# Re-pacing of the slot-table scatter, earlier first-weight splitting, and a deeper GELU ring with reordered final-phase stages

A Trainium2 kernel in raw Bass, reviewed for correctness before it was run.

## The reference

~~~python
import numpy as np
import jax
import jax.numpy as jnp
def _softmax(x, axis=-1):
    return jax.nn.softmax(x, axis=axis)
def _gelu(x):
    return jax.nn.gelu(x, approximate=True)
def _silu(x):
    return jax.nn.silu(x)
def _sigmoid(x):
    return jax.nn.sigmoid(x)
def _layernorm(x, axis=-1, eps=1e-05):
    m = jnp.mean(x, axis=axis, keepdims=True)
    v = jnp.var(x, axis=axis, keepdims=True)
    return (x - m) / jnp.sqrt(v + eps)
def _scatter_add(tgt, idx, src, axis=0):
    return tgt.at[idx].add(src)
def _segment_sum(src, seg, n):
    return jax.ops.segment_sum(src, seg, n)
kernel_name = 'mk_gnn_ffn_d1_gnn_r32_d356f4'
def setup_inputs(seed: int=0):
    np.random.seed(seed)
    _w = jnp.asarray
    def _rec_inputs():
        import jax
        import jax.numpy as jnp
        _gk = jax.random.key(seed)
        x = -0.0002117 + 1 * jax.random.normal(jax.random.fold_in(_gk, 1), (10000, 512), jnp.float32)
        src = jax.random.randint(jax.random.fold_in(_gk, 2), (10000,), 0, 10000, jnp.int32)
        dst = jnp.minimum((10000 * jax.random.uniform(jax.random.fold_in(_gk, 3), (10000,)) ** 2.0).astype(jnp.int32), 9999)
        _o = jnp.argsort(dst, stable=True)
        src = src[_o]
        dst = dst[_o]
        return (x, src, dst)
    x, src, dst = _rec_inputs()
    def _L0_gnn_setup():
        import jax, jax.numpy as jnp
        import numpy as np
        N_NODES = 50000
        N_EDGES = 25000
        D = 512
        N_LAYERS = 3
        EPS = 1e-12
        key = jax.random.key(seed)
        ks = jax.random.split(key, 6)
        x = jax.random.normal(ks[0], (N_NODES, D), dtype=jnp.float32)
        src = jax.random.randint(ks[1], (N_EDGES,), 0, N_NODES, dtype=jnp.int64)
        dst = jax.random.randint(ks[2], (N_EDGES,), 0, N_NODES, dtype=jnp.int64)
        scale = 1.0 / np.sqrt(D)
        W_self = jax.random.normal(ks[3], (N_LAYERS, D, D), dtype=jnp.float32) * scale
        W_neigh = jax.random.normal(ks[4], (N_LAYERS, D, D), dtype=jnp.float32) * scale
        b = jax.random.normal(ks[5], (N_LAYERS, D), dtype=jnp.float32) * 0.01
        return {'x': x, 'src': src, 'dst': dst, 'W_self': W_self, 'W_neigh': W_neigh, 'b': b}
    _L0_gnn_all = _L0_gnn_setup()
    _L0_gnn_in = {k: v for k, v in _L0_gnn_all.items() if k in ('W_self', 'W_neigh', 'b')}
    del _L0_gnn_all
    def _L0_ffn_setup():
        import jax, jax.numpy as jnp
        import numpy as np
        EPS = 1e-05
        TOP_K = 2
        def layer_norm(x, g, b):
            m = x.mean(-1, keepdims=True)
            v = ((x - m) ** 2).mean(-1, keepdims=True)
            return (x - m) / jnp.sqrt(v + EPS) * g + b
        key = jax.random.key(seed)
        ks = jax.random.split(key, 8)
        B, S, D, E, H = (8, 512, 512, 8, 64)
        x = jax.random.normal(ks[0], (B, S, D), dtype=jnp.float32)
        Wg = jax.random.normal(ks[1], (D, E), dtype=jnp.float32) * 0.02
        W1 = jax.random.normal(ks[2], (E, D, H), dtype=jnp.float32) * 0.02
        b1 = jnp.zeros((E, H), dtype=jnp.float32)
        W2 = jax.random.normal(ks[3], (E, H, D), dtype=jnp.float32) * 0.02
        b2 = jnp.zeros((E, D), dtype=jnp.float32)
        ln_g = jnp.ones((D,), dtype=jnp.float32)
        ln_b = jnp.zeros((D,), dtype=jnp.float32)
        out_g = jnp.ones((D,), dtype=jnp.float32)
        out_b = jnp.zeros((D,), dtype=jnp.float32)
        return {'x': x, 'Wg': Wg, 'W1': W1, 'b1': b1, 'W2': W2, 'b2': b2, 'ln_g': ln_g, 'ln_b': ln_b, 'out_g': out_g, 'out_b': out_b}
    _L0_ffn_all = _L0_ffn_setup()
    _L0_ffn_in = {k: v for k, v in _L0_ffn_all.items() if k in ('Wg', 'W1', 'b1', 'W2', 'b2', 'ln_g', 'ln_b', 'out_g', 'out_b')}
    del _L0_ffn_all
    return {'x': x, 'src': src, 'dst': dst, 'L0_gnn_W_self': _L0_gnn_in['W_self'], 'L0_gnn_W_neigh': _L0_gnn_in['W_neigh'], 'L0_gnn_b': _L0_gnn_in['b'], 'L0_ffn_Wg': _L0_ffn_in['Wg'], 'L0_ffn_W1': _L0_ffn_in['W1'], 'L0_ffn_b1': _L0_ffn_in['b1'], 'L0_ffn_W2': _L0_ffn_in['W2'], 'L0_ffn_b2': _L0_ffn_in['b2'], 'L0_ffn_ln_g': _L0_ffn_in['ln_g'], 'L0_ffn_ln_b': _L0_ffn_in['ln_b'], 'L0_ffn_out_g': _L0_ffn_in['out_g'], 'L0_ffn_out_b': _L0_ffn_in['out_b']}
def reference(x, src, dst, L0_gnn_W_self, L0_gnn_W_neigh, L0_gnn_b, L0_ffn_Wg, L0_ffn_W1, L0_ffn_b1, L0_ffn_W2, L0_ffn_b2, L0_ffn_ln_g, L0_ffn_ln_b, L0_ffn_out_g, L0_ffn_out_b):
    import jax
    import jax.numpy as jnp
    def _L0_gnn_ref(x, src, dst, W_self, W_neigh, b):
        import jax, jax.numpy as jnp
        import numpy as np
        N_NODES = 50000
        N_EDGES = 25000
        D = 512
        N_LAYERS = 3
        EPS = 1e-12
        n = x.shape[0]
        deg = jax.ops.segment_sum(jnp.ones_like(dst, dtype=x.dtype), dst, num_segments=n)
        deg = jnp.maximum(deg, 1.0)[:, None]
        h = x
        for l in range(N_LAYERS):
            h_neigh = jax.ops.segment_sum(h[src], dst, num_segments=n) / deg
            rst = h @ W_self[l] + h_neigh @ W_neigh[l] + b[l]
            rst = jax.nn.relu(rst)
            nrm = jnp.sqrt(jnp.sum(rst * rst, axis=-1, keepdims=True))
            h = rst / jnp.maximum(nrm, EPS)
        return h
    def _L0_ffn_ref(x, Wg, W1, b1, W2, b2, ln_g, ln_b, out_g, out_b):
        import jax, jax.numpy as jnp
        import numpy as np
        EPS = 1e-05
        TOP_K = 2
        def layer_norm(x, g, b):
            m = x.mean(-1, keepdims=True)
            v = ((x - m) ** 2).mean(-1, keepdims=True)
            return (x - m) / jnp.sqrt(v + EPS) * g + b
        xn = layer_norm(x, ln_g, ln_b)
        logits = jnp.einsum('bsd,de->bse', xn, Wg)
        probs = jax.nn.softmax(logits, axis=-1)
        top_p, top_i = jax.lax.top_k(probs, TOP_K)
        conf = top_p / top_p.sum(-1, keepdims=True)
        h = jax.nn.gelu(jnp.einsum('bsd,edh->bseh', xn, W1) + b1)
        o = jnp.einsum('bseh,ehd->bsed', h, W2) + b2
        sel = jnp.take_along_axis(o, top_i[..., None], axis=2)
        combined = jnp.einsum('bskd,bsk->bsd', sel, conf)
        return layer_norm(x + combined, out_g, out_b)
    x = x + _L0_gnn_ref(_layernorm(x, axis=-1), src, dst, L0_gnn_W_self, L0_gnn_W_neigh, L0_gnn_b)
    x = x + _L0_ffn_ref(_layernorm(x, axis=-1)[None], L0_ffn_Wg, L0_ffn_W1, L0_ffn_b1, L0_ffn_W2, L0_ffn_b2, L0_ffn_ln_g, L0_ffn_ln_b, L0_ffn_out_g, L0_ffn_out_b)[0]
    return x
_drawn_inputs = setup_inputs
def setup_inputs(seed=0):
    import zlib
    import numpy as np
    out = dict(_drawn_inputs(seed))
    spreads = {'L0_ffn_b1': (0.0, 0.8),
     'L0_ffn_b2': (0.0, 0.1),
     'L0_ffn_ln_g': (1.0, 0.6),
     'L0_ffn_ln_b': (0.0, 0.607),
     'L0_ffn_out_g': (1.0, 0.2),
     'L0_ffn_out_b': (0.0, 0.1)}
    factors = {'L0_gnn_b': 4.567, 'L0_ffn_W1': 3.699, 'L0_ffn_W2': 3.44}
    for name, (base, spread) in spreads.items():
        noise = np.random.default_rng([zlib.crc32(name.encode()), seed]).standard_normal(out[name].shape)
        drawn = base * np.exp(spread * noise) if base else spread * noise
        out[name] = jnp.asarray(drawn.astype(out[name].dtype))
    for name, factor in factors.items():
        out[name] = (out[name] * factor).astype(out[name].dtype)
    return out
~~~

## The kernel before

This version passed the check below.

Parts that the change does not touch are left out, as marked.

~~~python
from contextlib import ExitStack
import concourse.bass as bass
from concourse import mybir
ALU = mybir.AluOpType
ACT = mybir.ActivationFunctionType
AX = mybir.AxisListType
F32 = mybir.dt.float32
F16 = mybir.dt.float16
BF16 = mybir.dt.bfloat16
I32 = mybir.dt.int32
U32 = mybir.dt.uint32
P = 128
N = 10000
E = 10000
D = 512
KC = D // P
LAYERS = 3
EXPERTS = 8
HIDDEN = 64
EPT = P - 1
T = -(-E // EPT)
TN = -(-N // P)
NLAST = N - (TN - 1) * P
NP_, NF = 80, N // 80
SLOTS = T * P
N_FIRST = 2
STEP_GATE = 26
STEP_EDGES = 4
STEP_INFO = STEP_EDGES + 20
STEP_SLOTS = 28
STEP_SCATTER = 48
STEP_TABLES = 71
NODES_A_STEP = 7
X_RING = 4
def WSTEP(m):
    return 2 + 4 * (m - N_FIRST) + (m == 6)
GRING = 4
BIG = float(1 << 20)
LN_EPS = 1e-5
CARRY = 2.0 ** 14
WUP = 2.0 ** 12
LN_UP = 2.0 ** 10
H_UP = 2.0 ** 14
FF_UP = 2.0 ** 5
CONF_UP = 2.0 ** 6
W2_MOST = 2.0 ** 18
GROUP = 4
HT_RING = 8
X2_RING = 16
Y_LN, Y_H = 2.0 ** 8, 2.0 ** 13
ROOT_D = 22.63
class Tile:
    def __init__(self, t, run=0):
        self.t, self.run = t, run
    def __add__(self, n):
        return Tile(self.t + n, self.run)
    @property
    def n(self):
        return self.t + self.run * T
    @property
    def own(self):
        return Tile(self.t)
    def slot(self, ring):
        return self.t % ring
    @property
    def group(self):
        return self.t // GROUP
    @property
    def place(self):
        return self.t % GROUP
    @property
    def ends_group(self):
        return self.place == GROUP - 1 or self.t == T - 1
    def landed(self, ring):
        before = self.run * ((T + ring - 1 - self.t % ring) // ring)
        return 16 * (self.t // ring + 1 + before)
def run_steps(tiles, stages, begin, end, run=0):
    for step in range(begin, end):
        for off, f in stages:
            if 0 <= step + off < tiles:
                f(Tile(step + off, run))
def run_tiles(tiles, stages, run=0):
    offs = [o for o, _ in stages]
    run_steps(tiles, stages, -max(max(offs), 0), tiles - min(min(offs), 0), run)
def run_plan(tiles, stages, jobs, windows=()):
    offs = [o for o, _ in stages]
    begin, end = -max(max(offs), 0), tiles - min(min(offs), 0)
    cuts = sorted({begin, end} | {j[0] for j in jobs} | {e for w in windows for e in w[:2]})
    for a, b in zip(cuts, cuts[1:]):
        for at, f, arg in jobs:
            if at == a:
                f() if arg is None else f(arg)
        run_steps(tiles, stages + [(0, f) for x, y, f in windows if x <= a and b <= y], a, b)
def after(eng, sem, n):
    if n > 0:
        eng.wait_ge(sem, n)
class NaturalSems:
    def __init__(self, sem):
        self.x = [sem(f"p0_x{i}") for i in range(X_RING)]
# ... lines 100 to 181 left out
def build(nc, x, src, dst, W_self, W_neigh, b, Wg, W1, b1, W2, b2, ln_g, ln_b, out_g, out_b, out):
    with ExitStack() as ctx:
        def sb(name, shape, dt=F32):
            return ctx.enter_context(nc.sbuf_tensor(name, shape, dt))
        def ps(name, shape, dt=F32):
            return ctx.enter_context(nc.psum_tensor(name, shape, dt))
        def sem(name):
            return ctx.enter_context(nc.semaphore(name))
        def dram(name, shape, dt):
            return nc.dram_tensor(name, shape, dt)
# ... lines 192 to 196 left out
        NAMES = ["n0", "s0", "n1", "s1", "n2", "s2", "w1", "w2"]
        WT = {n: sb(f"w_{n}", [P, 2, KC, D], F16) for n in NAMES}
# ... lines 199 to 250 left out
        G = [sb(f"G{i}", [P, 2 * D], F16) for i in range(2)]
# ... lines 252 to 254 left out
        X = [sb(f"X{i}", [P, D]) for i in range(2)]
        R = [sb(f"R{i}", [P, D]) for i in range(2)]
        RR = [sb(f"RR{i}", [P, D]) for i in range(2)]
        junk = sb("junk", [P, D])
        HH = [sb(f"HH{i}", [P, 2, D], F16) for i in range(2)]
        HT = [sb(f"HT{i}", [P, 2, KC, P], F16) for i in range(2)]
        YB = [sb(f"YB{i}", [P, 2 * D], F16) for i in range(2)]
        SB = [sb(f"SB{i}", [P, D]) for i in range(2)]
# ... lines 263 to 303 left out
        s_tables = sem("s_tables")
        def view(at, parts, n, dt=F32):
            v = area[0:parts, at:at + n]
            return v if dt is F32 else v.bitcast(dt)
# ... lines 308 to 319 left out
        NB = 0
# ... lines 321 to 332 left out
        M_OF = {"n0": (W_neigh, 0), "s0": (W_self, 0), "n1": (W_neigh, 1), "s1": (W_self, 1),
                "n2": (W_neigh, 2), "s2": (W_self, 2)}
        C = {n: i for i, n in enumerate(NAMES)}
        CG, CB = 8, 9
        FINAL = 10
        ctx.enter_context(nc.allow_non_contiguous_dma(reason="the layernorm's gain and bias, as columns"))
        block = ctx.enter_context(nc.Block())
        slot_sems = SlotSems(sem)
        ph = [NaturalSems(sem), slot_sems, slot_sems, slot_sems]
        f3 = FfnSems(sem)
        XR = [area[:, 16 * D + D * i:16 * D + D * (i + 1)] for i in range(X_RING)]
        def ring(at, n):
            return [area[:, at + D * i:at + D * (i + 1)] for i in range(n)]
        X2 = ring(0, X2_RING)
        XN = ring(16 * D, 2)
        GEL = ring(18 * D, 2)
        Z = ring(20 * D, 2)
        rawf = raw.rearrange("p a c n -> p (a c n)")
        OUT = [rawf[:, D * i:D * (i + 1)] for i in range(2)]
        FH = [rawf[:, D * (2 + i):D * (3 + i)].bitcast(F16).rearrange("p (a n) -> p a n", a=2) for i in range(2)]
        HS = [rawf[:, D * (4 + i):D * (5 + i)] for i in range(2)]
        HTR = []
        for name in ("n0", "s0"):
            flat = WT[name].rearrange("p a c n -> p (a c n)")
            HTR += [flat[:, 2 * D * i:2 * D * (i + 1)].rearrange("p (a c n) -> p a c n", a=2, c=KC) for i in range(4)]
        late = WT["n1"].rearrange("p a c n -> p (a c n)").bitcast(F32)
        late_at = [0]
        def lt(n, dt=F32, parts=P):
            at = late_at[0]
            late_at[0] = at + n
            v = late[0:parts, at:at + n]
            return v if dt is F32 else v.bitcast(dt)
        sumx = lt(2 * GROUP).rearrange("p (i t) -> p i t", i=2)
        nmean = lt(2 * GROUP).rearrange("p (i t) -> p i t", i=2)
# ... lines 367 to 382 left out
        WTT = [lt(P // 2, F16) for i in range(4)]
# ... lines 384 to 402 left out
        def _(sp):
# ... lines 404 to 446 left out
            def table_starts():
                sp.wait_ge(s_infoz, 2)
                sp.dma_start(info.rearrange("(p k) two -> p (k two)", p=NP_), zero).then_inc(s_tinit, 16)
                sp.dma_start(table.rearrange("(p k) two -> p k two", p=T), tinit).then_inc(s_tinit, 16)
            def store(t):
                rows = P if not (t.t == TN - 1) else NLAST
# ... lines 453 to 486 left out
            def turn_x(t):
                t = t.own
                i, q = t.slot(2), t.slot(HT_RING)
                sp.wait_ge(f3.xhi, (t + 1).n)
                sp.wait_ge(f3.xlo, (t + 1).n)
                after(sp, f3.down, (t + (1 - HT_RING)).n)
# ... lines 493 to 497 left out
        def _(pool):
# ... lines 499 to 524 left out
            pool.memset(powers[:, :, 1:2], 0.5).then_inc(s_const, 1)
            def columns(index, value, to, limit, rows, i, at, count):
                for k in range(at, at + count):
                    pool.indirect_dma_start(
                        to[:, :], bass.IndirectOffsetOnAxis(ap=index[0:rows, k:k + 1], axis=0),
                        value[0:rows, k, :], None, bounds_check=limit, oob_is_err=False).then_inc(s_sc[i], 16)
            def largest_norm(m):
                pool.wait_ge(s_cmax, m + 1)
# ... lines 533 to 541 left out
            def edge_columns_in():
                pool.wait_ge(s_tinit, 32)
                pool.wait_ge(s_scat_in, 1)
            def info_columns(t):
                g = t + -STEP_EDGES
                i = g.slot(2)
                after(pool, s_sc[i], 64 * (g.t // 2))
                columns(dstT, infoT, info, node_limit, P, i, g.t * 4, 4)
            def info_done():
                for i in range(2):
                    pool.wait_ge(s_sc[i], 640)
                pool.dma_start(nI, info.rearrange("(p k) two -> p k two", p=NP_)).then_inc(s_nload, 16)
            def slot_columns(t):
                g = t + -STEP_SCATTER
                i = t.slot(2)
                pool.wait_ge(s_sc[i], (g + -2).landed(2) * 4 + 640)
                columns(slotT, ndT, table, slot_limit, NF, i, g.t * 4, 4)
            def slot_columns_in():
                pool.wait_ge(s_scat_in, 2)
            def slot_columns_done():
                for i in range(2):
                    pool.wait_ge(s_sc[i], 1280)
                pool.dma_start(tI, table.rearrange("(p k) two -> p k two", p=T)).then_inc(s_tload, 16)
            run_plan(TN, [(4, dev0)],
                     [(WSTEP(m) + 2, largest_norm, m) for m in range(N_FIRST, len(NAMES))]
                     + [(STEP_GATE + 2, largest_norm, CG), (STEP_EDGES, edge_columns_in, None), (STEP_INFO, info_done, None),
                        (STEP_SCATTER, slot_columns_in, None), (STEP_SCATTER + 20, slot_columns_done, None)],
                     [(STEP_EDGES, STEP_INFO, info_columns), (STEP_SCATTER, STEP_SCATTER + 20, slot_columns)])
            pool.wait_ge(s_tables, 1)
            for l in (1, 2, 3):
                s = ph[l]
                last = ph[l - 1]
                tiles = TN if l == 1 else T
                for i in range(2):
                    pool.wait_ge(last.ys[i], (2 if l == 3 else 1) * 16 * ((tiles + 1 - i) // 2))
                    if l == 1:
                        pool.wait_ge(last.s2[i], 16 * ((tiles + 1 - i) // 2))
                def gather(t, s=s, l=l):
                    i = t.slot(GRING)
                    after(pool, s.agg, (t + (1 - GRING)).n)
# ... lines 582 to 584 left out
                def by_node(t, s=s, l=l):
# ... lines 586 to 589 left out
                    else:
                        after(pool, f3.x2, (own + -1).n)
                    to, frm = (Sl[i], Sd0) if l == 1 else (X[i], x)
                    pool.indirect_dma_start(to[:, :], None, frm[:, :],
# ... lines 594 to 624 left out
            def norm3(t):
# ... lines 626 to 628 left out
                after(pool, f3.x2, (o + -1).n)
                pool.tensor_scalar(ssm[:, i:i + 1], ss[:, i:i + 1], 1e-24, None, ALU.max).then_inc(f3.ssf, 1)
                pool.wait_ge(f3.ssf, o.t + 1)
                pool.tensor_tensor(scl[:, i:i + 1], ssm[:, i:i + 1], halfpow[:, 1:2], ALU.pow).then_inc(s.sc, 1)
# ... lines 633 to 656 left out
        def _(act):
# ... lines 658 to 660 left out
            def squares(m):
# ... lines 662 to 667 left out
                if name == "w2":
                    act.wait_ge(s_bload, 16 * 15)
                    act.activation(sqb2[:, :], b2r[0:EXPERTS, :], ACT.Square).then_inc(s_sqb, 1)
            def weight_hi(m):
                act.wait_ge(s_scale, m + 1)
                act.activation(WT[NAMES[m]][:, 0, :, :], raw[:, m % 2, :, :], ACT.Copy, scale=ups[:, m:m + 1]
# ... lines 674 to 687 left out
            def yhi(t, l):
                i = t.slot(2)
                s = ph[l]
                act.wait_ge(s.y, (t + 1).n)
                if t.t >= 2:
                    act.wait_ge(s.ys[i], (t + -2).landed(2))
                k = Y_LN / (WUP * LN_UP) if l == 0 else Y_H / (WUP * H_UP)
                act.activation(YB[i][:, 0:D], psY[i][:, :], ACT.Copy, scale=k).then_inc(s.yhi, 1)
            def turn0(t):
                i = t.slot(2)
                act.wait_ge(s.tr, (t + 1).n)
                after(act, s.sp, (t + -1).n)
                act.activation(HT[i][:, :, :, :], psT[i][:, :, :, :], ACT.Copy).then_inc(s.ht, 1)
            rest = range(N_FIRST, len(NAMES))
            run_plan(TN, [(2, hi0), (0, lambda t: yhi(t, 0)), (1, turn0)],
                     [(-1, weight_hi, 0), (0, weight_hi, 1)] + [(WSTEP(m) + 4, weight_hi, m) for m in rest]
                     + [(WSTEP(m), squares, m) for m in rest] + [(STEP_GATE, gate_squares, None)])
            def carry_hi(t, l):
                s = ph[l]
                i, nxt = t.slot(2), t + 1
                if t.t == T - 1:
                    return
                act.wait_ge(s.agg, (t + 1).n)
                o = nxt.slot(GRING)
                act.wait_ge(s.g[o], nxt.landed(GRING))
                act.activation(G[o][0:1, 0:D], (psA3 if l == 3 else psA)[i][0:1, :], ACT.Copy, scale=1.0 / CARRY
                               ).then_inc(s.chi, 1)
            def relu(t, l):
                s = ph[l]
                i = t.slot(2)
# ... lines 718 to 720 left out
                else:
                    after(act, f3.x2, (t.own + -1).n)
                act.activation(RR[i][:, :], R[i][:, :], ACT.Relu).then_inc(s.rr, 1)
            def hhi(t, l):
# ... lines 725 to 730 left out
            def first_carry(l):
                act.wait_ge(ph[l].g[0], Tile(0, l - 1).landed(GRING))
                act.activation(G[0][0:1, :], G[0][0:1, :], ACT.Copy, scale=0.0).then_inc(ph[l].c0, 1)
            for l in (1, 2):
# ... lines 735 to 737 left out
            first_carry(3)
            def sum_squares3(t):
                i = t.slot(2)
                act.wait_ge(ph[3].rr, (t + 1).n)
                after(act, f3.ssf, (t.own + -1).n)
                act.activation(junk[:, :], RR[i][:, :], ACT.Square, accum_out=ss[:, i:i + 1]).then_inc(ph[3].dv2, 1)
            def x2_deviations(t):
                t = t.own
                i, j = t.group % 2, t.place
                act.wait_ge(f3.mean, (t + 1).n)
                after(act, f3.lnv, t.group - 1)
                act.activation(junk[:, :], X2[t.slot(X2_RING)], ACT.Square, bias=nmean[:, i, j:j + 1],
                               accum_out=ssx[:, i, j:j + 1]).then_inc(f3.dev, 1)
            def xn(t):
                t = t.own
                i, g = t.slot(2), t.group % 2
                act.wait_ge(f3.nb, t.group + 1)
                after(act, f3.xlo, (t + -1).n)
                act.activation(XN[i], X2[t.slot(X2_RING)], ACT.Identity, bias=nbb[:, g, t.place:t.place + 1],
                               scale=pwb[:, g, t.place, 0:1]).then_inc(f3.xn, 1)
            def xhi(t):
                t = t.own
                i = t.slot(2)
                act.wait_ge(f3.xn, (t + 1).n)
                if t.t >= 2:
                    act.wait_ge(f3.ht[(t + -2).slot(HT_RING)], (t + -2).landed(HT_RING))
                act.activation(HH[i][:, 0, :], XN[i], ACT.Copy).then_inc(f3.xhi, 1)
            def gate_tanh(t):
                t = t.own
                if not t.ends_group:
                    return
                g, k = t.group, t.place + 1
                act.wait_ge(f3.gap, g + 1)
                after(act, f3.w48, g - 1)
                act.activation(thb[:, g % 2, 0:k], gapb[:, g % 2, 0:k], ACT.Tanh, scale=0.5).then_inc(f3.th, 1)
            def weights_in(t):
                t = t.own
                i = t.slot(4)
                act.wait_ge(f3.wt, (t + 1).n)
                after(act, f3.down, (t + -3).n)
                act.activation(WTT[i][:, :], psWT[:, 0:P], ACT.Copy).then_inc(f3.wtt, 1)
            def gelu(t):
                t = t.own
                i = t.slot(2)
                act.wait_ge(f3.up, (t + 1).n)
                after(act, f3.hs, (t + -1).n)
                c = C["w1"]
                act.activation(GEL[i], psH[:, :], ACT.Gelu_apprx_tanh, scale=downs[:, c:c + 1]).then_inc(f3.gel, 1)
            def fhi(t):
                t = t.own
                i = t.slot(2)
                act.wait_ge(f3.hs, (t + 1).n)
                after(act, f3.down, (t + -1).n)
                act.activation(FH[i][:, 0, :], HS[i], ACT.Copy).then_inc(f3.fhi, 1)
            run_tiles(T, [(4, lambda t: carry_hi(t, 3)), (-8, fhi), (3, x2_deviations),
                          (4, lambda t: relu(t, 3)), (4, sum_squares3), (-7, weights_in), (-1, xn), (-1, xhi),
                          (-3, gate_tanh), (-7, gelu)], 2)
        @block.vector
        def _(dve):
            n = [0]
            def link(ins):
                n[0] += 1
                ins.then_inc(s_dv, 1)
                dve.wait_ge(s_dv, n[0])
            dve.memset(eDi, -1).then_inc(s_epad, 1)
            dve.memset(eNi, -1).then_inc(s_epad, 1)
            dve.memset(eSi, 0).then_inc(s_epad, 1)
            dve.memset(zero, 0.0).then_inc(s_infoz, 1)
            link(dve.memset(tinit[:, :, 0:1], BIG))
# ... lines 807 to 816 left out
            def scales(c, k):
                dve.wait_ge(s_nrm, k)
                if c == C["w1"]:
                    link(dve.tensor_reduce(small[:, 2:3], b1b[:, :], AX.X, ALU.max, apply_absolute_value=True))
                    link(dve.tensor_scalar(nrm[:, c:c + 1], small[:, 2:3], 1.0 / 32, nrm[:, c:c + 1], ALU.mult, ALU.max))
                bits = nrm[:, c:c + 1].bitcast(U32)
# ... lines 823 to 869 left out
            def bias_columns():
# ... lines 871 to 873 left out
                dve.tensor_scalar(small[:, 0:1], ones[:, 0:1], 1.0, None, ALU.mult).then_inc(s_bm, 1)
            def weight_norm(m):
                dve.wait_ge(s_cn, m + 1)
                link(dve.tensor_reduce(cmax[:, m:m + 1], psA[0][:, :], AX.X, ALU.max))
                dve.tensor_scalar(cmax[:, m:m + 1], cmax[:, m:m + 1], 1e-30, None, ALU.max).then_inc(s_cmax, 1)
            def weight_scale(m):
                scales(m, m + 1).then_inc(s_scale, 1)
            def weight_lo(m):
                dve.wait_ge(s_scale, m + 1)
                dve.wait_ge(s_whi, m + 1)
# ... lines 884 to 902 left out
            def gate_norm():
                dve.wait_ge(s_cn, 9)
                link(dve.tensor_reduce(cmax[:, CG:CG + 1], psA[0][:, 0:EXPERTS], AX.X, ALU.max))
                dve.tensor_scalar(cmax[:, CG:CG + 1], cmax[:, CG:CG + 1], 1e-30, None, ALU.max).then_inc(s_cmax, 1)
            def gate_parts():
                link(scales(CG, 9))
# ... lines 909 to 968 left out
            def stats0(t):
                i = t.slot(X_RING)
                dve.wait_ge(s.x[i], t.landed(X_RING))
                after(dve, s.dv, t.t)
                dve.bn_stats(st6[:, :], XR[i]).then_inc(s.r, 1)
# ... lines 974 to 1005 left out
            def sev(t, l):
# ... lines 1007 to 1009 left out
                if t.t >= 2:
                    dve.wait_ge(s.s2[i], (t + -2).landed(2))
                c = C[f"s{l}"]
                dve.scalar_tensor_tensor(SB[i][:, :], psS[i][:, :], downs[:, c:c + 1], bias[:, l, :],
                                         ALU.mult, ALU.add).then_inc(s.sev, 1)
            def unplaced_nodes():
# ... lines 1016 to 1020 left out
                link(dve.tensor_tensor_scan(nCZ, ones[0:NP_, 0:NF], nZ, 0.0, ALU.mult, ALU.add))
                dve.tensor_copy(small[0:NP_, 5:6], nCZ[:, NF - 1:NF]).then_inc(s_tab, 1)
            def node_ranks():
                dve.wait_ge(s_tabp, 4)
# ... lines 1025 to 1035 left out
            def slots_by_node():
                dve.wait_ge(s_free, NF)
                link(dve.tensor_tensor(nSL, nSL, nR, ALU.add))
                link(dve.tensor_tensor(nSL, nSL, nZ, ALU.mult))
                link(dve.tensor_tensor(nSL, nSL, nI[:, :, 0], ALU.add))
                dve.tensor_scalar(nDG, nI[:, :, 1], 1.0, None, ALU.max).then_inc(s_tab, 1)
            def slots_turned():
                dve.wait_ge(s_tabp, 5)
                link(dve.tensor_copy(slotT[0:NF, :], psA[1][0:NF, 0:NP_]))
                link(dve.tensor_copy(ndT[0:NF, :, 0], psA[1][0:NF, NP_:2 * NP_]))
                dve.tensor_copy(ndT[0:NF, :, 1], psA[1][0:NF, 2 * NP_:3 * NP_]).then_inc(s_scat_in, 1)
            def slot_table_loaded():
                dve.wait_ge(s_tload, 16)
                link(dve.tensor_copy(tA, tI[:, :, 0]))
                dve.tensor_copy(tB, tI[:, :, 1]).then_inc(s_tab, 1)
            def tables():
# ... lines 1052 to 1054 left out
                link(dve.tensor_copy(poutT[:, :], permf))
                link(dve.scalar_tensor_tensor(pinT[:, :], permf, float(N), permf, ALU.is_lt, ALU.mult))
                link(dve.reciprocal(invdeg[:, :], degf))
                for l in range(LAYERS):
                    c = C[f"n{l}"]
                    link(dve.tensor_scalar(invs[:, l, :], invdeg[:, :], downs[:, c:c + 1],
                                           WUP / (Y_LN if l == 0 else Y_H), ALU.mult, ALU.mult))
                dve.tensor_scalar(small[:, 0:1], ones[:, 0:1], 1.0, None, ALU.mult).then_inc(s_tables, 1)
            FREE_STEPS = -(-NF // NODES_A_STEP)
            rest = range(N_FIRST, len(NAMES))
            run_plan(TN,
                     [(-1, lambda t: sev(t, 0)), (2, norm0), (4, stats0), (2, lo0), (0, lambda t: ylo(t, 0))],
                     [(-3, weight_norm, 1), (-2, weight_scale, 1), (-1, weight_lo, 0), (0, weight_lo, 1),
                      (0, self_down, None), (1, bias_columns, None), (1, edges, None), (3, edges_turned, None)]
                     + [(WSTEP(m) + 2, weight_norm, m) for m in rest] + [(WSTEP(m) + 3, weight_scale, m) for m in rest]
                     + [(WSTEP(m) + 5, weight_lo, m) for m in rest]
                     + [(WSTEP(C["w1"]) - 1, gain, None), (WSTEP(C["w1"]), gate_gain, None),
                        (STEP_GATE + 2, gate_norm, None),
                        (STEP_GATE + 3, gate_parts, None),
                        (STEP_GATE + 5, bias1_parts, None), (STEP_GATE + 7, last_scales, None),
                        (STEP_GATE + 9, bias2_parts, None),
                        (STEP_SLOTS - 2, unplaced_nodes, None),
                        (STEP_SLOTS, node_ranks, None), (STEP_SLOTS + FREE_STEPS, slots_by_node, None),
                        (STEP_SCATTER - 1, slots_turned, None), (STEP_TABLES, slot_table_loaded, None),
                        (STEP_TABLES + 2, tables, None)],
                     [(STEP_SLOTS, STEP_SLOTS + FREE_STEPS, free_slots)])
            def one_hot(t, l):
# ... lines 1082 to 1084 left out
                dve.tensor_scalar(Sm[i][:, :], iota16[:, :], colT[:, t.t:t.t + 1], rowval[:, 0:1],
                                  ALU.is_equal, ALU.mult).then_inc(s.smat, 1)
            def carry_lo(t, l):
                s = ph[l]
                i, o = t.slot(2), (t + 1).slot(GRING)
                if t.t == T - 1:
                    return
                dve.wait_ge(s.chi, (t + 1).n - t.run)
                dve.scalar_tensor_tensor(G[o][0:1, D:2 * D], (psA3 if l == 3 else psA)[i][0:1, :], 1.0 / CARRY,
                                         G[o][0:1, 0:D], ALU.mult, ALU.subtract).then_inc(s.clo, 1)
            def combine(t, l):
                s = ph[l]
                i = t.slot(2)
                if l == 1:
                    dve.wait_ge(s.x[i], t.landed(2))
                else:
                    dve.wait_ge(s.xs[i], Tile(t.t, l - 2).landed(2))
                dve.wait_ge(s.agg, (t + 1).n)
                after(dve, s.rr, (t + -1).n)
# ... lines 1104 to 1111 left out
            def sum_floor(t, l):
# ... lines 1113 to 1116 left out
                up = 1.0 if l == 3 else H_UP ** -2
                dve.tensor_scalar(ssm[:, i:i + 1], ss[:, i:i + 1], 1e-24, up, ALU.max, ALU.mult).then_inc(s.ss, 1)
            def hlo(t, l):
                s = ph[l]
# ... lines 1121 to 1130 left out
            dve.memset(W128[:, :, :, 6 * EXPERTS:P], 0.0).then_inc(f3.pad, 1)
            def x2(t):
                i, q = t.slot(2), t.slot(X2_RING)
                dve.wait_ge(s.sc, (t + 1).n)
                dve.wait_ge(s.rr, (t + 1).n)
                t = t.own
                dve.wait_ge(s.xg[i], t.landed(2))
                after(dve, f3.o, (t + (1 - X2_RING)).n)
                dve.scalar_tensor_tensor(X2[q], RR[i][:, :], scl[:, i:i + 1], X[i][:, :], ALU.mult, ALU.add,
                                         accum_out=sumx[:, t.group % 2, t.place:t.place + 1]).then_inc(f3.x2, 1)
            def x2_mean(t):
                t = t.own
                i, j = t.group % 2, t.place
                dve.wait_ge(f3.x2, (t + 1).n)
                after(dve, f3.dev, GROUP * (t.group - 1))
                dve.tensor_scalar(nmean[:, i, j:j + 1], sumx[:, i, j:j + 1], -1.0 / D, None, ALU.mult
                                  ).then_inc(f3.mean, 1)
            def group_vars(t):
# ... lines 1149 to 1157 left out
                dve.tensor_scalar(vvb[:, i, 0:k, 1], ssx[:, i, 0:k], 1.0 / D, LN_EPS, ALU.mult, ALU.add
                                  ).then_inc(f3.lnv, 1)
            def group_scales(t):
                t = t.own
                if not t.ends_group:
# ... lines 1163 to 1173 left out
            def xlo(t):
                t = t.own
                i = t.slot(2)
                dve.wait_ge(f3.xhi, (t + 1).n)
                dve.tensor_tensor(HH[i][:, 1, :], XN[i], HH[i][:, 0, :], ALU.subtract).then_inc(f3.xlo, 1)
            def logits(t):
                t = t.own
                dve.wait_ge(f3.gate, (t + 1).n)
                dve.scalar_tensor_tensor(lgb[:, t.group % 2, t.place, :], psG[:, 0:EXPERTS], downs[:, CG:CG + 1], bgb[:, :],
                                         ALU.mult, ALU.add).then_inc(f3.logit, 1)
            def largest(t):
                t = t.own
                i, j = t.group % 2, t.place
                dve.wait_ge(f3.logit, (t + 1).n)
                dve.max(gvb[:, i, j, :], lgb[:, i, j, :]).then_inc(f3.top, 1)
            def largest_index(t):
                t = t.own
# ... lines 1191 to 1202 left out
            def hots(t):
# ... lines 1204 to 1209 left out
                dve.tensor_tensor(hotb[:, i, 0:k, :, :],
                                  iota_row[:, 0:EXPERTS].unsqueeze(1).unsqueeze(1).to_broadcast([P, k, 2, EXPERTS]),
                                  gib[:, i, 0:k, 0:2].unsqueeze(3).to_broadcast([P, k, 2, EXPERTS]), ALU.is_equal
                                  ).then_inc(f3.hot, 1)
            def confidences(t):
                t = t.own
                if not t.ends_group:
                    return
                g, k = t.group, t.place + 1
                i, q = g % 2, g % 4
# ... lines 1220 to 1225 left out
                after(dve, f3.wt, GROUP * (g - 1))
                for j in range(3):
                    part = plb if j == 2 else prb
                    w = dve.tensor_tensor(W128[:, i, 0:k, 2 * EXPERTS * j:2 * EXPERTS * (j + 1)].rearrange(
                        "p t (k e) -> p t k e", k=2), hotb[:, i, 0:k, :, :],
                                          part[:, 0:k, :].unsqueeze(3).to_broadcast([P, k, 2, EXPERTS]), ALU.mult)
                w.then_inc(f3.w48, 1)
            def hs(t):
                t = t.own
                i = t.slot(2)
                dve.wait_ge(f3.gel, (t + 1).n)
                dve.wait_ge(f3.spread, (t + 1).n)
                dve.scalar_tensor_tensor(HS[i], GEL[i], downs[:, CB:CB + 1], psW[:, :], ALU.mult, ALU.mult
                                         ).then_inc(f3.hs, 1)
            def flo(t):
                t = t.own
                i = t.slot(2)
                dve.wait_ge(f3.fhi, (t + 1).n)
                dve.tensor_tensor(FH[i][:, 1, :], HS[i], FH[i][:, 0, :], ALU.subtract).then_inc(f3.flo, 1)
            def z_stats(t):
                t = t.own
                dve.wait_ge(f3.down, (t + 1).n)
                dve.bn_stats(st6b[:, :], psO[t.slot(2)][:, :]).then_inc(f3.bnz, 1)
            def z_mean_var(t):
                t = t.own
# ... lines 1251 to 1256 left out
                dve.wait_ge(f3.aggz, (t + 1).n)
                dve.scalar_tensor_tensor(Z[i], psO[i][:, :], zm[:, i, 0:1], ogb[:, :], ALU.subtract, ALU.mult
                                         ).then_inc(f3.o1, 1)
            def result(t):
                t = t.own
                i = t.slot(2)
                dve.wait_ge(f3.o1, (t + 1).n)
                dve.wait_ge(f3.zr, (t + 1).n)
                if t.t >= 2:
                    dve.wait_ge(f3.out[i], (t + -2).landed(2))
                dve.scalar_tensor_tensor(OUT[i], Z[i], zr[:, i:i + 1], X2[t.slot(X2_RING)], ALU.mult, ALU.add
                                         ).then_inc(f3.o, 1)
            run_tiles(T, [(-8, hs), (3, x2), (2, group_scales), (-4, confidences), (4, lambda t: carry_lo(t, 3)), (3, x2_mean),
                          (4, lambda t: combine(t, 3)), (-3, logits), (-8, flo), (-3, largest),
                          (-3, largest_index), (6, lambda t: one_hot(t, 3)), (-3, gaps), (3, group_vars),
                          (-9, z_stats), (-3, hots), (-9, z_mean_var), (-10, result), (-9, z_gain), (-1, xlo)], 2)
        @block.tensor
        def _(pe):
            pe.wait_ge(s_const, 1)
            pe.wait_ge(s_constv, 1)
            def tp(o, i, rows):
                return pe.transpose(o, i, iden[0:rows, 0:rows])
            def bias_products():
                m = C["w1"]
                pe.wait_ge(s_bm, 1)
                pe.wait_ge(s_wload[m % 2], 64 * (m // 2 + 1))
# ... lines 1283 to 1364 left out
            def aggregate(t, l):
                s = ph[l]
                i = t.slot(2)
                g = t.slot(GRING)
                pe.wait_ge(s.g[g], t.landed(GRING))
                pe.wait_ge(s.smat, (t + 1).n)
                if t.t == 0:
# ... lines 1372 to 1378 left out
            for l in (1, 2):
                run_tiles(T, [(0, lambda t, l=l: neigh(t, l)), (1, lambda t, l=l: turn(t, l)),
                                     (0, lambda t, l=l: own(t, l)), (3, lambda t, l=l: aggregate(t, l))], l - 1)
            def gate(t):
                t = t.own
                pe.wait_ge(f3.ht[t.slot(HT_RING)], t.landed(HT_RING))
                after(pe, f3.logit, t.t)
                products(pe, psG[:, 0:EXPERTS], HTR[t.slot(HT_RING)], wg16.rearrange("p c (a e) -> p a c e", a=2)
                         ).then_inc(f3.gate, 1)
            def turn_w(t):
                t = t.own
# ... lines 1390 to 1392 left out
                pe.transpose(psWT[:, 0:P], W128[:, t.group % 2, t.place, :], iden16[:, :]).then_inc(f3.wt, 1)
            def up(t):
                t = t.own
                h = HTR[t.slot(HT_RING)]
                w = WT["w1"]
                after(pe, f3.gel, t.t)
                for m in range(KC):
# ... lines 1400 to 1405 left out
                    mm = pe.matmul(psH[:, cols], b1s[:, cols], c2row[:, :], start=False, stop=True)
                mm.then_inc(f3.up, 1)
            def spread_w(t):
                t = t.own
                pe.wait_ge(f3.wtt, (t + 1).n)
                after(pe, f3.hs, t.t)
                for m in range(KC):
                    mm = pe.matmul(psW[:, m * P:(m + 1) * P], spread[:, m * P:(m + 1) * P], WTT[t.slot(4)][:, :],
                                   start=True, stop=True)
                mm.then_inc(f3.spread, 1)
            def down(t):
                t = t.own
                i = t.slot(2)
                h = HTR[t.slot(HT_RING)]
                pe.wait_ge(f3.fhi, (t + 1).n)
                pe.wait_ge(f3.flo, (t + 1).n)
                after(pe, f3.o1, (t + -1).n)
                products(pe, psO[i][:, :], FH[i].rearrange("p a (c n) -> p a c n", c=KC), WT["w2"], stop=False)
                for a in range(2):
                    for c in range(KC):
                        pe.matmul(psO[i][:, c * P:(c + 1) * P], h[:, a, c, :], iden_up[:, :], start=False, stop=False)
                pe.matmul(psO[i][:, :], WTT[t.slot(4)][:, :], b2s[:, :], start=False, stop=True).then_inc(f3.down, 1)
            s = ph[3]
            run_tiles(T, [(4, lambda t: aggregate(t, 3)), (-9, down), (-7, turn_w),
                          (-7, up), (-7, spread_w), (-2, gate)], 2)
_INS = ['x', 'src', 'dst', 'L0_gnn_W_self', 'L0_gnn_W_neigh', 'L0_gnn_b', 'L0_ffn_Wg', 'L0_ffn_W1', 'L0_ffn_b1',
        'L0_ffn_W2', 'L0_ffn_b2', 'L0_ffn_ln_g', 'L0_ffn_ln_b', 'L0_ffn_out_g', 'L0_ffn_out_b']
_OUTS = [((N, D), 'float32')]
def kernel(**inputs):
    import numpy as _np
    import concourse.bacc as _bacc
    from concourse import mybir as _mybir
    from concourse.bass_utils import run_bass_kernel_spmd as _run
    nc = _bacc.Bacc("TRN2", target_bir_lowering=False, num_devices=1)
    arrays, args = {}, []
    for name in _INS:
        a = _np.ascontiguousarray(inputs[name])
        arrays[f"in_{name}_dram"] = a
        args.append(nc.dram_tensor(f"in_{name}_dram", a.shape, _mybir.dt.from_np(a.dtype), kind="ExternalInput").ap())
    for i, (shape, dtype) in enumerate(_OUTS):
        dt = _mybir.dt.from_np(_np.dtype(dtype))
        args.append(nc.dram_tensor(f"out_{i}_dram", shape, dt, kind="ExternalOutput").ap())
    build(nc, *args)
    r = _run(nc, [arrays], core_ids=[0])
    return r.results[0]["out_0_dram"]
~~~

## The change

The change smooths the schedule of a GNN-plus-FFN kernel. The slot-table scatter is spread over 27 steps of three columns instead of 20 steps of four, the table jobs move later, and `run_plan` is extended so that a job past the last tile step still runs. The first two weights are split into high and low parts earlier. In the last phase the up-projection and GELU run four tiles sooner into an eight-deep `GEL` ring built from idle buffers, and the ACT and DVE stages are reordered so that the aggregation chain comes first.

~~~diff
--- before.py
+++ after.py
@@ -28,9 +28,11 @@
 STEP_EDGES = 4
 STEP_INFO = STEP_EDGES + 20
 STEP_SLOTS = 28
 STEP_SCATTER = 48
-STEP_TABLES = 71
+SLOTS_A_STEP = 3
+SCATTER_STEPS = -(-80 // SLOTS_A_STEP)
+STEP_TABLES = 78
 NODES_A_STEP = 7
 X_RING = 4
 def WSTEP(m):
     return 2 + 4 * (m - N_FIRST) + (m == 6)
@@ -46,8 +48,9 @@
 W2_MOST = 2.0 ** 18
 GROUP = 4
 HT_RING = 8
 X2_RING = 16
+GEL_RING = 8
 Y_LN, Y_H = 2.0 ** 8, 2.0 ** 13
 ROOT_D = 22.63
 class Tile:
     def __init__(self, t, run=0):
@@ -83,9 +86,9 @@
     offs = [o for o, _ in stages]
     run_steps(tiles, stages, -max(max(offs), 0), tiles - min(min(offs), 0), run)
 def run_plan(tiles, stages, jobs, windows=()):
     offs = [o for o, _ in stages]
-    begin, end = -max(max(offs), 0), tiles - min(min(offs), 0)
+    begin, end = -max(max(offs), 0), max([tiles - min(min(offs), 0)] + [j[0] + 1 for j in jobs])
     cuts = sorted({begin, end} | {j[0] for j in jobs} | {e for w in windows for e in w[:2]})
     for a, b in zip(cuts, cuts[1:]):
         for at, f, arg in jobs:
             if at == a:
@@ -350,8 +353,9 @@
         rawf = raw.rearrange("p a c n -> p (a c n)")
         OUT = [rawf[:, D * i:D * (i + 1)] for i in range(2)]
         FH = [rawf[:, D * (2 + i):D * (3 + i)].bitcast(F16).rearrange("p (a n) -> p a n", a=2) for i in range(2)]
         HS = [rawf[:, D * (4 + i):D * (5 + i)] for i in range(2)]
+        GEL += [sq[:, i, :] for i in range(4)] + [rawf[:, D * i:D * (i + 1)] for i in (6, 7)]
         HTR = []
         for name in ("n0", "s0"):
             flat = WT[name].rearrange("p a c n -> p (a c n)")
             HTR += [flat[:, 2 * D * i:2 * D * (i + 1)].rearrange("p (a c n) -> p a c n", a=2, c=KC) for i in range(4)]
@@ -550,24 +554,26 @@
             def info_done():
                 for i in range(2):
                     pool.wait_ge(s_sc[i], 640)
                 pool.dma_start(nI, info.rearrange("(p k) two -> p k two", p=NP_)).then_inc(s_nload, 16)
+            def slots_sent(g):
+                return sum(min(SLOTS_A_STEP, 80 - SLOTS_A_STEP * k) for k in range(g % 2, g, 2))
             def slot_columns(t):
-                g = t + -STEP_SCATTER
-                i = t.slot(2)
-                pool.wait_ge(s_sc[i], (g + -2).landed(2) * 4 + 640)
-                columns(slotT, ndT, table, slot_limit, NF, i, g.t * 4, 4)
+                g = (t + -STEP_SCATTER).t
+                at = g * SLOTS_A_STEP
+                pool.wait_ge(s_sc[g % 2], 640 + 16 * slots_sent(g))
+                columns(slotT, ndT, table, slot_limit, NF, g % 2, at, min(SLOTS_A_STEP, 80 - at))
             def slot_columns_in():
                 pool.wait_ge(s_scat_in, 2)
             def slot_columns_done():
                 for i in range(2):
-                    pool.wait_ge(s_sc[i], 1280)
+                    pool.wait_ge(s_sc[i], 640 + 16 * slots_sent(SCATTER_STEPS + (SCATTER_STEPS + i) % 2))
                 pool.dma_start(tI, table.rearrange("(p k) two -> p k two", p=T)).then_inc(s_tload, 16)
             run_plan(TN, [(4, dev0)],
                      [(WSTEP(m) + 2, largest_norm, m) for m in range(N_FIRST, len(NAMES))]
                      + [(STEP_GATE + 2, largest_norm, CG), (STEP_EDGES, edge_columns_in, None), (STEP_INFO, info_done, None),
-                        (STEP_SCATTER, slot_columns_in, None), (STEP_SCATTER + 20, slot_columns_done, None)],
-                     [(STEP_EDGES, STEP_INFO, info_columns), (STEP_SCATTER, STEP_SCATTER + 20, slot_columns)])
+                        (STEP_SCATTER, slot_columns_in, None), (STEP_SCATTER + SCATTER_STEPS, slot_columns_done, None)],
+                     [(STEP_EDGES, STEP_INFO, info_columns), (STEP_SCATTER, STEP_SCATTER + SCATTER_STEPS, slot_columns)])
             pool.wait_ge(s_tables, 1)
             for l in (1, 2, 3):
                 s = ph[l]
                 last = ph[l - 1]
@@ -699,9 +705,9 @@
                 after(act, s.sp, (t + -1).n)
                 act.activation(HT[i][:, :, :, :], psT[i][:, :, :, :], ACT.Copy).then_inc(s.ht, 1)
             rest = range(N_FIRST, len(NAMES))
             run_plan(TN, [(2, hi0), (0, lambda t: yhi(t, 0)), (1, turn0)],
-                     [(-1, weight_hi, 0), (0, weight_hi, 1)] + [(WSTEP(m) + 4, weight_hi, m) for m in rest]
+                     [(-2, weight_hi, 0), (-1, weight_hi, 1)] + [(WSTEP(m) + 4, weight_hi, m) for m in rest]
                      + [(WSTEP(m), squares, m) for m in rest] + [(STEP_GATE, gate_squares, None)])
             def carry_hi(t, l):
                 s = ph[l]
                 i, nxt = t.slot(2), t + 1
@@ -777,22 +783,22 @@
                 after(act, f3.down, (t + -3).n)
                 act.activation(WTT[i][:, :], psWT[:, 0:P], ACT.Copy).then_inc(f3.wtt, 1)
             def gelu(t):
                 t = t.own
-                i = t.slot(2)
+                i = t.slot(GEL_RING)
                 act.wait_ge(f3.up, (t + 1).n)
-                after(act, f3.hs, (t + -1).n)
+                after(act, f3.hs, (t + (1 - GEL_RING)).n)
                 c = C["w1"]
                 act.activation(GEL[i], psH[:, :], ACT.Gelu_apprx_tanh, scale=downs[:, c:c + 1]).then_inc(f3.gel, 1)
             def fhi(t):
                 t = t.own
                 i = t.slot(2)
                 act.wait_ge(f3.hs, (t + 1).n)
                 after(act, f3.down, (t + -1).n)
                 act.activation(FH[i][:, 0, :], HS[i], ACT.Copy).then_inc(f3.fhi, 1)
-            run_tiles(T, [(4, lambda t: carry_hi(t, 3)), (-8, fhi), (3, x2_deviations),
-                          (4, lambda t: relu(t, 3)), (4, sum_squares3), (-7, weights_in), (-1, xn), (-1, xhi),
-                          (-3, gate_tanh), (-7, gelu)], 2)
+            run_tiles(T, [(4, lambda t: carry_hi(t, 3)), (-8, fhi), (4, lambda t: relu(t, 3)),
+                          (4, sum_squares3), (3, x2_deviations), (-7, weights_in), (-1, xn), (-1, xhi),
+                          (-3, gate_tanh), (-3, gelu)], 2)
         @block.vector
         def _(dve):
             n = [0]
             def link(ins):
@@ -1063,9 +1069,9 @@
             FREE_STEPS = -(-NF // NODES_A_STEP)
             rest = range(N_FIRST, len(NAMES))
             run_plan(TN,
                      [(-1, lambda t: sev(t, 0)), (2, norm0), (4, stats0), (2, lo0), (0, lambda t: ylo(t, 0))],
-                     [(-3, weight_norm, 1), (-2, weight_scale, 1), (-1, weight_lo, 0), (0, weight_lo, 1),
+                     [(-3, weight_norm, 1), (-2, weight_scale, 1), (-2, weight_lo, 0), (0, weight_lo, 1),
                       (0, self_down, None), (1, bias_columns, None), (1, edges, None), (3, edges_turned, None)]
                      + [(WSTEP(m) + 2, weight_norm, m) for m in rest] + [(WSTEP(m) + 3, weight_scale, m) for m in rest]
                      + [(WSTEP(m) + 5, weight_lo, m) for m in rest]
                      + [(WSTEP(C["w1"]) - 1, gain, None), (WSTEP(C["w1"]), gate_gain, None),
@@ -1234,9 +1240,9 @@
                 t = t.own
                 i = t.slot(2)
                 dve.wait_ge(f3.gel, (t + 1).n)
                 dve.wait_ge(f3.spread, (t + 1).n)
-                dve.scalar_tensor_tensor(HS[i], GEL[i], downs[:, CB:CB + 1], psW[:, :], ALU.mult, ALU.mult
+                dve.scalar_tensor_tensor(HS[i], GEL[t.slot(GEL_RING)], downs[:, CB:CB + 1], psW[:, :], ALU.mult, ALU.mult
                                          ).then_inc(f3.hs, 1)
             def flo(t):
                 t = t.own
                 i = t.slot(2)
@@ -1265,10 +1271,10 @@
                 if t.t >= 2:
                     dve.wait_ge(f3.out[i], (t + -2).landed(2))
                 dve.scalar_tensor_tensor(OUT[i], Z[i], zr[:, i:i + 1], X2[t.slot(X2_RING)], ALU.mult, ALU.add
                                          ).then_inc(f3.o, 1)
-            run_tiles(T, [(-8, hs), (3, x2), (2, group_scales), (-4, confidences), (4, lambda t: carry_lo(t, 3)), (3, x2_mean),
-                          (4, lambda t: combine(t, 3)), (-3, logits), (-8, flo), (-3, largest),
+            run_tiles(T, [(-8, hs), (4, lambda t: carry_lo(t, 3)), (4, lambda t: combine(t, 3)), (3, x2), (3, x2_mean),
+                          (-4, confidences), (-3, logits), (-8, flo), (2, group_scales), (-3, largest),
                           (-3, largest_index), (6, lambda t: one_hot(t, 3)), (-3, gaps), (3, group_vars),
                           (-9, z_stats), (-3, hots), (-9, z_mean_var), (-10, result), (-9, z_gain), (-1, xlo)], 2)
         @block.tensor
         def _(pe):
@@ -1426,9 +1432,9 @@
                         pe.matmul(psO[i][:, c * P:(c + 1) * P], h[:, a, c, :], iden_up[:, :], start=False, stop=False)
                 pe.matmul(psO[i][:, :], WTT[t.slot(4)][:, :], b2s[:, :], start=False, stop=True).then_inc(f3.down, 1)
             s = ph[3]
             run_tiles(T, [(4, lambda t: aggregate(t, 3)), (-9, down), (-7, turn_w),
-                          (-7, up), (-7, spread_w), (-2, gate)], 2)
+                          (-3, up), (-7, spread_w), (-2, gate)], 2)
 _INS = ['x', 'src', 'dst', 'L0_gnn_W_self', 'L0_gnn_W_neigh', 'L0_gnn_b', 'L0_ffn_Wg', 'L0_ffn_W1', 'L0_ffn_b1',
         'L0_ffn_W2', 'L0_ffn_b2', 'L0_ffn_ln_g', 'L0_ffn_ln_b', 'L0_ffn_out_g', 'L0_ffn_out_b']
 _OUTS = [((N, D), 'float32')]
 def kernel(**inputs):
~~~

## The check

The check is the build for the chip, then a run in the instruction-level simulator with its race detector on. The run must end, and the outputs must be finite and agree with the reference within bounds. The ways it can end:

A. it passes
B. a data race: two accesses to the same memory (SBUF, PSUM or DRAM) that nothing orders, a PSUM bank conflict among them
C. a semaphore race: a wait that different increments can meet, or an increment or clear that is not ordered with a wait and can change what the wait sees
D. deadlock or hang: instructions wait on each other for ever, whether the build finds the cycle, the simulator stops, or the run times out
E. NaN or inf turns up in an output or on the way
F. wrong values: finite, but they differ from the reference by more than the check allows
G. a read of memory that was never written or still holds another tile's data, or an access out of bounds
H. the build refuses the kernel: no space, an operand or instruction that the hardware rules do not allow, or a check of the builder such as low-precision accumulation
I. the chip stops the program with an error

## The review, before the run

**GEL ring.** ACT `gelu(t)` writes slot t%8 and DVE `hs(t)` reads it.
- The write waits `after(act, f3.hs, (t + (1 - GEL_RING)).n)`, which is hs count t-7, so `hs(t-8)` is done.
- `hs` waits `f3.gel` at t+1 and indexes `t.slot(GEL_RING)`. The lag from step t+3 to t+8 is five tiles, so eight slots suffice.
- `OUT`, `FH` and `HS` take rawf 0–5, so rawf 6 and 7 do not overlap them.
- `sq` and the upper half of `raw` were last used in phase 0. `gelu(0)` follows `up(0)`, which follows `gate(0)`. That gate waits `f3.ht`, and so DVE and ACT work of phase 3. Older readers are therefore ordered.
- The declaration of `sq` is not shown; it must be fp32, with nothing else using it in phase 3.

**psH.** `up(t)` still has `after(pe, f3.gel, t.t)`, and `gelu` waits `f3.up`. `up(t)` at step t+3 follows `gate(t)` at t+2, which waited for HTR. The HTR slot is released only by `f3.down`.

**HS reuse.** `f3.gel` used to imply `fhi(t-2)`, because GELU ran late on ACT. It no longer does. Two other paths hold:
- `flo(t-2)` on DVE waits `f3.fhi` two steps before `hs(t)`.
- `hs(t)` waits `f3.spread`. `spread_w(t)` follows `down(t-2)` on PE, and that matmul waited for both fhi and flo.

**Deadlock, step S.**
- DVE now runs `carry_lo(S+4)` and `combine(S+4)` before `x2(S+3)`. They need `aggregate(S+4)`, first on PE, and `carry_hi(S+4)`, first on ACT. Neither needs step S of DVE.
- `turn_w(S-7)` may wait for `confidences(S-4)`, sixth on DVE, behind only those early items.
- `xn(S-1)` may wait for `group_scales(S+2)`, now ninth. It sits behind `flo(S-8)`, which needs `fhi(S-8)`, second on ACT, and behind `logits(S-3)`, which needs PE step S-1.
- `gelu(S-3)` needs `up(S-3)` in PE step S, which needs `gelu(S-4)` from ACT step S-1.
- No cycle is found. The Pool stage order is not shown; a cycle would need `gather(S+5)` queued behind a wait on `x2(S+3)`, which is unlikely.

**Scatter counts.** Info leaves 640 on each `s_sc`. With 27 steps, the even steps send 13·3+2 = 41 columns and the odd steps 13·3 = 39, which makes 80. `slots_sent(28)` and `slots_sent(27)` give 41 and 39, so the final waits are 1296 and 1264. Each wait in `slot_columns` equals everything already issued on that semaphore. The last batch has `at` 78 and count 2, in range.

**Plan end.** Pool finishes at step 75, DVE loads at 78 and `tables` runs at 80. DVE's old end was 80, so that job would have been dropped. The new end is 81. Tile bounds are still guarded in `run_steps`.

**Early weights.** ACT `weight_hi(0)` at -2 needs `s_scale` 1. DVE issues `weight_scale(1)`, then `weight_lo(0)`, which waits `s_whi` 1. `weight_hi(1)` at -1 needs the scale already issued. There is no cycle.

**Least trust: `junk`.** ACT now runs `sum_squares3(S+4)` and then `x2_deviations(S+3)`, both writing `junk`. Formerly the semaphores between them also ordered these writes: `f3.mean` through the norm chain one way, `rr` the other. Now `f3.mean` for S+3 says nothing of the squares of S+4, so only ACT program order separates two writes of a tile that nobody reads. The Trainium skill's page "VectorE: DVE Perf Modes" warns of read-after-write on one engine. This is write-after-write on an in-order queue, so it should be accepted, but a strict detector could report it.

**Numerics.** The arithmetic is unchanged if `sq` is fp32.

Chances: A 0.67, B 0.16, C 0.02, D 0.05, E 0.01, F 0.04, G 0.02, H 0.02, I 0.01.

Forecast: A

## The result

The version failed with a data race.

~~~text
RaceCondition: Single-core race (core 0)
WRITE(junk) without proper synchronization with prior op WRITE(junk) which is Activation instruction #895, but this WRITE is only synchronized with Activation instructions through #894.
Prior Instruction I-7769 : ACT Activation wait:S[relu]>=160 out=[dt.float32@junk_set:[[512, 128], [1, 512]], dt.float32@ss_set+1:[[2, 128], [1, 1]]] in=[dt.float32@RR1_set:[[512, 128], [1, 512]], 0, 1, 0] func=ActivationFunctionType.Square  update:S[sumsq]++1
Current Instruction I-7771 : ACT Activation wait:S[f3_mean]>=1 out=[dt.float32@junk_set:[[512, 128], [1, 512]], dt.float32@w_n1_set+16:[[2048, 128], [1, 1]]] in=[dt.float32@area_set:[[12288, 128], [1, 512]], dt.float32@w_n1_set+8:[[2048, 128], [1, 1]], 1, 0] func=ActivationFunctionType.Square  update:S[f3_dev]++1
~~~

## The repair

A later version passed the same check. Against the failing version:

~~~diff
--- before.py
+++ after.py
@@ -746,19 +746,19 @@
                 i = t.slot(2)
                 act.wait_ge(ph[3].rr, (t + 1).n)
                 after(act, f3.ssf, (t.own + -1).n)
                 act.activation(junk[:, :], RR[i][:, :], ACT.Square, accum_out=ss[:, i:i + 1]).then_inc(ph[3].dv2, 1)
             def x2_deviations(t):
                 t = t.own
                 i, j = t.group % 2, t.place
                 act.wait_ge(f3.mean, (t + 1).n)
                 after(act, f3.lnv, t.group - 1)
-                act.activation(junk[:, :], X2[t.slot(X2_RING)], ACT.Square, bias=nmean[:, i, j:j + 1],
+                act.activation(SB[t.slot(2)][:, :], X2[t.slot(X2_RING)], ACT.Square, bias=nmean[:, i, j:j + 1],
                                accum_out=ssx[:, i, j:j + 1]).then_inc(f3.dev, 1)
             def xn(t):
                 t = t.own
                 i, g = t.slot(2), t.group % 2
                 act.wait_ge(f3.nb, t.group + 1)
                 after(act, f3.xlo, (t + -1).n)
                 act.activation(XN[i], X2[t.slot(X2_RING)], ACT.Identity, bias=nbb[:, g, t.place:t.place + 1],
                                scale=pwb[:, g, t.place, 0:1]).then_inc(f3.xn, 1)
             def xhi(t):
~~~

## Why

**The lines.** Two ACT stages of the last phase write the same scratch tile. `sum_squares3` has `act.activation(junk[:, :], RR[i][:, :], ACT.Square, accum_out=ss[:, i:i + 1])`. `x2_deviations` has `act.activation(junk[:, :], X2[t.slot(X2_RING)], ACT.Square, ...)`. The change did not touch either body. It moved `(3, x2_deviations)` from in front of `(4, lambda t: relu(t, 3))` to behind `(4, sum_squares3)`.

**Which trips the message names.** T is 79, since 10000/127 rounds up, and the phase runs with run 2. `(t + 1).n` for `sum_squares3` is therefore t + 1 + 158. The prior instruction waits `S[relu]>=160`, so t = 1, which agrees with `RR1_set` and `ss_set+1`. The current instruction waits `S[f3_mean]>=1`. `x2_deviations` uses `t.own`, so this is tile 0. Both fall in step -3, the second step of the ACT loop, which starts at -4.

**Order of events after the change.** In step -3 ACT issues `carry_hi(1)`, `relu(1)`, `sum_squares3(1)` and `x2_deviations(0)`.
- `sum_squares3(1)` waits for `ph[3].rr`, which `relu(1)` raises. This covers ACT up to `relu(1)`, which fits "through #894".
- The squares are then #895, one further on.
- `x2_deviations(0)` waits only for `f3.mean` at 1. That comes from `x2_mean(0)` and `x2(0)`, which concern tile 0. Its `after(act, f3.lnv, t.group - 1)` is no wait at group 0.
- No wait that ACT has passed by then covers the completion of `sum_squares3(1)`, so the detector counts the second write to `junk` as unordered.

By the same count the gap recurs on every trip except the last, where no later squares exist. The run shows only the first.

**Why the earlier order passed.** There `x2_deviations(0)` came before `relu(1)`, and `sum_squares3(1)` came after it. The squares' wait on `relu(1)` covered every earlier ACT instruction, the deviations included. In the other direction, `f3.mean` for a tile follows from that tile's norm, and hence from its squares. The middle of that chain, the head of `norm3`, is in lines left out.

**The repair.** One line differs: the deviations now write `SB[t.slot(2)][:, :]`. `SB` is declared with the same shape and dtype as `junk`. The two stages no longer share bytes, so the pair cannot conflict.
- Successive squares on `junk` stay ordered: `sum_squares3(t+1)` waits for `relu(t+1)`, which ACT issues after `sum_squares3(t)`.
- Successive deviations stay ordered too. Before `x2_deviations(t)`, for every tile but the last, ACT has already waited for `relu(t+1)`, and `relu(t+1)` was issued after `x2_deviations(t-1)`. Tile 78 has no later `relu`; there `xhi(73)`, one step earlier, has waited for `xn(73)`, which ACT issued after `x2_deviations(77)`. By that count one spare tile would do (not run).

This removes the shared memory rather than hiding the report. The stage order stays as changed. Putting `x2_deviations` back in front of `relu` should also restore the ordering (not run).

**What has no part in it.** The scatter pacing, `run_plan`'s new end, the earlier weight splitting, the `GEL` ring, the earlier `up` and the DVE order are all unchanged in the repaired version, which passed the same check.

**Not settled.** Instruction I-7770 is not identified. The last earlier uses of `SB` are not all visible; that they are ordered before the new writes rests on the passing run.

## On a chip

No harm is shown: both `junk` writes are discarded results, the sums go to separate `accum_out` columns, and no printed line reads `junk`. The Trainium skill's "TensorE: Matmul & The Clock Gate" calls the ScalarE queue strict FIFO, while its "ScalarE: Activation LUTs" says that back-to-back ACTIVATEs overlap by about 93 ns, so the order of landing of two adjacent writes is not established, but as far as the printed lines show it would change no value here. This rests on the code and those two pages; nothing was run on a chip.

## The review in hindsight

The review found the exact place and named it as least trusted. It wrote that "`f3.mean` for S+3 says nothing of the squares of S+4, so only ACT program order separates two writes of a tile that nobody reads". That is the fault, and the tool's message confirms it. It also saw that semaphores ordered both directions before the change.

It then chose A, giving B only 0.16. The step that went wrong is "This is write-after-write on an in-order queue, so it should be accepted". The sentence went on to allow that "a strict detector could report it", but acceptance was taken as likelier from two things that did not decide this check: the in-order queue, and the fact that nobody reads the data.

The code pointed the other way. ACT waits for its own completions, as in `act.wait_ge(ph[3].rr, (t + 1).n)` and `act.wait_ge(f3.xn, (t + 1).n)`. DVE's `link` waits after each instruction it wraps. The two ACT waits guard a read after a write, so they are a hint and not proof for two writes, but they show that program order on one engine was not relied on there. Since the old order covered the `junk` writes in both directions, the earlier pass was no evidence that an uncovered pair is tolerated. The case named in the check, two accesses that nothing orders, then applied directly.

## What to carry to other kernels

When stages of one engine are reordered, list every tile that two of them write, scratch outputs beside an `accum_out` included, and count again which completed instruction each stage's waits cover. An instruction that happened to sit between two writers, with a wait on its completion, may have been the only thing ordering them. This race detector reported write against write on one engine's queue even though no printed line reads the data; separate scratch tiles remove the conflict between the two writers, and the earlier and successive uses of each tile must then be checked in turn.
